# Priming four loop semaphores from the vector engine and shifting every wait on them by one, in a raw two-layer masked graph-attention kernel with layer norm

A Trainium2 kernel in raw Bass, reviewed for correctness before it was run.

## The reference

~~~python
import numpy as np
import jax
import jax.numpy as jnp
def _softmax(x, axis=-1):
    return jax.nn.softmax(x, axis=axis)
def _gelu(x):
    return jax.nn.gelu(x, approximate=True)
def _silu(x):
    return jax.nn.silu(x)
def _sigmoid(x):
    return jax.nn.sigmoid(x)
def _layernorm(x, axis=-1, eps=1e-05):
    m = jnp.mean(x, axis=axis, keepdims=True)
    v = jnp.var(x, axis=axis, keepdims=True)
    return (x - m) / jnp.sqrt(v + eps)
def _scatter_add(tgt, idx, src, axis=0):
    return tgt.at[idx].add(src)
def _segment_sum(src, seg, n):
    return jax.ops.segment_sum(src, seg, n)
kernel_name = 'mk_adj_resnorm_d2_adj_r2_d3a5c9'
def setup_inputs(seed: int=0):
    np.random.seed(seed)
    _w = jnp.asarray
    def _rec_inputs():
        import jax
        import jax.numpy as jnp
        _gk = jax.random.key(seed)
        x = -0.0002928 + 1 * jax.random.normal(jax.random.fold_in(_gk, 1), (2048, 256), jnp.float32)
        _a = jax.random.bernoulli(jax.random.fold_in(_gk, 2), 0.000976562, (2048, 2048))
        adj = _a
        return (x, adj)
    x, adj = _rec_inputs()
    def _L0_gnn_setup():
        import jax, jax.numpy as jnp
        import numpy as np
        N = 4096
        D = 256
        NEG = -1e+30
        key = jax.random.key(seed)
        ks = jax.random.split(key, 5)
        neuron_states = jax.random.normal(ks[0], (N, D), dtype=jnp.float32)
        adjacency = jax.random.bernoulli(ks[1], 0.05, (N, N))
        Wq = jax.random.normal(ks[2], (D, D), dtype=jnp.float32) / np.sqrt(D)
        Wk = jax.random.normal(ks[3], (D, D), dtype=jnp.float32) / np.sqrt(D)
        Wv = jax.random.normal(ks[4], (D, D), dtype=jnp.float32) / np.sqrt(D)
        return {'neuron_states': neuron_states, 'adjacency': adjacency, 'Wq': Wq, 'Wk': Wk, 'Wv': Wv}
    _L0_gnn_all = _L0_gnn_setup()
    _L0_gnn_in = {k: v for k, v in _L0_gnn_all.items() if k in ('Wq', 'Wk', 'Wv')}
    del _L0_gnn_all
    def _L1_gnn_setup():
        import jax, jax.numpy as jnp
        import numpy as np
        N = 4096
        D = 256
        NEG = -1e+30
        key = jax.random.key(seed)
        ks = jax.random.split(key, 5)
        neuron_states = jax.random.normal(ks[0], (N, D), dtype=jnp.float32)
        adjacency = jax.random.bernoulli(ks[1], 0.05, (N, N))
        Wq = jax.random.normal(ks[2], (D, D), dtype=jnp.float32) / np.sqrt(D)
        Wk = jax.random.normal(ks[3], (D, D), dtype=jnp.float32) / np.sqrt(D)
        Wv = jax.random.normal(ks[4], (D, D), dtype=jnp.float32) / np.sqrt(D)
        return {'neuron_states': neuron_states, 'adjacency': adjacency, 'Wq': Wq, 'Wk': Wk, 'Wv': Wv}
    _L1_gnn_all = _L1_gnn_setup()
    _L1_gnn_in = {k: v for k, v in _L1_gnn_all.items() if k in ('Wq', 'Wk', 'Wv')}
    del _L1_gnn_all
    return {'x': x, 'adj': adj, 'L0_gnn_Wq': _L0_gnn_in['Wq'], 'L0_gnn_Wk': _L0_gnn_in['Wk'], 'L0_gnn_Wv': _L0_gnn_in['Wv'], 'L1_gnn_Wq': _L1_gnn_in['Wq'], 'L1_gnn_Wk': _L1_gnn_in['Wk'], 'L1_gnn_Wv': _L1_gnn_in['Wv']}
def reference(x, adj, L0_gnn_Wq, L0_gnn_Wk, L0_gnn_Wv, L1_gnn_Wq, L1_gnn_Wk, L1_gnn_Wv):
    import jax
    import jax.numpy as jnp
    def _L0_gnn_ref(neuron_states, adjacency, Wq, Wk, Wv):
        import jax, jax.numpy as jnp
        import numpy as np
        N = 4096
        D = 256
        NEG = -1e+30
        q = neuron_states @ Wq.T
        k = neuron_states @ Wk.T
        v = neuron_states @ Wv.T
        mask = adjacency.T
        scores = jnp.where(mask, q @ k.T, NEG)
        attn = jax.nn.softmax(scores, axis=1)
        attn = jnp.where(mask, attn, 0.0)
        return attn @ v
    def _L1_gnn_ref(neuron_states, adjacency, Wq, Wk, Wv):
        import jax, jax.numpy as jnp
        import numpy as np
        N = 4096
        D = 256
        NEG = -1e+30
        q = neuron_states @ Wq.T
        k = neuron_states @ Wk.T
        v = neuron_states @ Wv.T
        mask = adjacency.T
        scores = jnp.where(mask, q @ k.T, NEG)
        attn = jax.nn.softmax(scores, axis=1)
        attn = jnp.where(mask, attn, 0.0)
        return attn @ v
    x = _layernorm(x + _L0_gnn_ref(x, adj, L0_gnn_Wq, L0_gnn_Wk, L0_gnn_Wv), axis=-1)
    x = _layernorm(x + _L1_gnn_ref(x, adj, L1_gnn_Wq, L1_gnn_Wk, L1_gnn_Wv), axis=-1)
    return x
_drawn_inputs = setup_inputs
def setup_inputs(seed=0):
    import zlib
    import numpy as np
    out = dict(_drawn_inputs(seed))
    spreads = {}
    factors = {}
    for name, (base, spread) in spreads.items():
        noise = np.random.default_rng([zlib.crc32(name.encode()), seed]).standard_normal(out[name].shape)
        drawn = base * np.exp(spread * noise) if base else spread * noise
        out[name] = jnp.asarray(drawn.astype(out[name].dtype))
    for name, factor in factors.items():
        out[name] = (out[name] * factor).astype(out[name].dtype)
    return out
~~~

## The kernel before

This version passed the check below.

~~~python
import concourse.bass as bass
from concourse import mybir
from contextlib import ExitStack
F32 = mybir.dt.float32
BF16 = mybir.dt.bfloat16
FP8 = mybir.dt.float8e4
U8 = mybir.dt.uint8
U32 = mybir.dt.uint32
ALU = mybir.AluOpType
ACT = mybir.ActivationFunctionType
AX = mybir.AxisListType.X
P = 128
N = 2048
D = 256
T = N // P
H = D // P
LAYERS = 2
EPS = 1e-5
TRUE_AS_FP8 = 2.0 ** -9
NO_EDGE = -(2.0 ** 100)
def build(nc, x, adj, wq, wk, wv, out):
    ctx = ExitStack()
    with ctx:
        def sb(name, shape, dt):
            return ctx.enter_context(nc.sbuf_tensor(name, shape, dt))
        def pb(name, shape, dt):
            return ctx.enter_context(nc.psum_tensor(name, shape, dt))
        def sem(name):
            return ctx.enter_context(nc.semaphore(name))
        X = [sb(f"X{n}", [P, T, D], F32) for n in range(LAYERS + 1)]
        A = sb("A", [P, T, N // 4], U32)
        W = sb("W", [P, LAYERS, 3, H, D], F32)
        M = sb("M", [P, LAYERS, H, D], F32)
        WvT = sb("WvT", [P, LAYERS, H, D], F32)
        ident = sb("ident", [P, P], F32)
        no_edge_ident = sb("no_edge_ident", [P, P], BF16)
        stage = sb("stage", [P, D], F32)
        xT = sb("xT", [P, H, N], F32)
        qT = sb("qT", [P, H, P], F32)
        not_adj = sb("not_adj", [P, T, P // 4], U32)
        top = sb("top", [P, 1], F32)
        neg_top = sb("neg_top", [P, 1], F32)
        has_edge = sb("has_edge", [P, 1], F32)
        total = sb("total", [P, 1], F32)
        inv = sb("inv", [P, 1], F32)
        inv2 = sb("inv2", [P, 1], F32)
        prob = sb("prob", [P, N], F32)
        probT = sb("probT", [P, T, P], F32)
        yT = sb("yT", [P, H, P], F32)
        stats = sb("stats", [P, 6], F32)
        hrow = sb("hrow", [P, D], F32)
        st = sb("st", [P, T, 6], F32)
        mean2, gap, m2, mean, gap2, m2e, var_out = (sb(n, [P, T], F32) for n in "mean2 gap m2 mean gap2 m2e var_out".split())
        var_eps = sb("var_eps", [P, T], F32)
        std = sb("std", [P, T], F32)
        rstd = sb("rstd", [P, T], F32)
        S = pb("S", [P, N], F32)
        psT = [pb(f"psT{n}", [P, 4, P], F32) for n in range(2)]
        psA = pb("psA", [P, H, D], F32)
        psB = pb("psB", [P, H, D], F32)
        names = ("x_in w_in a_in ident_set consts m_ps m_sb wv_ps wv_sb staged xt_ps xt_sb q_ps q_sb slab scored "
                 "topped neg_topped exped t_ps t_act t_dve y_ps y_sb o_ps res stat moments summed inved inv2ed "
                 "var_ready std_ready rstd_ready normed stored ln kept").split()
        s = {n: sem(n) for n in names}
        block = ctx.enter_context(nc.Block())
        @block.sync
        def _(eng):
            for L in range(LAYERS):
                for n, w in enumerate((wq[L], wk[L], wv[L])):
                    eng.dma_start(W[:, L, n, :, :], w.rearrange("(h p) d -> p h d", p=P)).then_inc(s["w_in"], 16)
            eng.dma_start(X[0][:, :, :], x.rearrange("(t p) d -> p t d", p=P)).then_inc(s["x_in"], 16)
            for c in range(4):
                eng.dma_start(A[:, 4 * c:4 * c + 4, :],
                              adj[512 * c:512 * c + 512, :].rearrange("(t p) n -> p t n", p=P)).then_inc(s["a_in"], 16)
            eng.wait_ge(s["normed"], LAYERS * T)
            eng.dma_start(out.rearrange("(t p) d -> p t d", p=P), X[LAYERS][:, :, :]).then_inc(s["stored"], 16)
            eng.wait_ge(s["stored"], 16)
        @block.gpsimd
        def _(eng):
            eng.memset(ident[:, :], 0.0).then_inc(s["ident_set"], 1)
            eng.memset(no_edge_ident[:, :], 0.0).then_inc(s["ident_set"], 1)
            eng.wait_ge(s["ident_set"], 2)
            eng.affine_select(out=ident[:, :], in_=ident[:, :], compare_op=ALU.not_equal, fill=1.0,
                              base=0, pattern=[[-1, P]], channel_multiplier=1).then_inc(s["consts"], 1)
            eng.affine_select(out=no_edge_ident[:, :], in_=no_edge_ident[:, :], compare_op=ALU.not_equal,
                              fill=NO_EDGE / TRUE_AS_FP8, base=0, pattern=[[-1, P]],
                              channel_multiplier=1).then_inc(s["consts"], 1)
            for L in range(LAYERS):
                if L == 0:
                    eng.wait_ge(s["x_in"], 16)
                else:
                    eng.wait_ge(s["normed"], L * T)
                with eng.Fori(0, T) as t:
                    if True:
                        eng.wait_ge(s["xt_ps"], t + L * T)
                    eng.tensor_copy(stage[:, :], X[L][:, bass.ds(t, 1), :].rearrange("p a d -> p (a d)")).then_inc(s["staged"], 1)
                with eng.Fori(0, T) as t:
                    eng.wait_ge(s["res"], t + (L * T + 1))
                    eng.tensor_copy(X[L + 1][:, bass.ds(t, 1), :].rearrange("p a d -> p (a d)"), hrow[:, :]).then_inc(s["kept"], 1)
        @block.scalar
        def _(act):
            for L in range(LAYERS):
                act.wait_ge(s["m_ps"], L + 1)
                act.activation(M[:, L, :, :], psA[:, :, :], ACT.Copy).then_inc(s["m_sb"], 1)
                act.wait_ge(s["wv_ps"], L + 1)
                act.activation(WvT[:, L, :, :], psB[:, :, :], ACT.Copy).then_inc(s["wv_sb"], 1)
            for L in range(LAYERS):
                with act.Fori(0, T) as t:
                    act.wait_ge(s["xt_ps"], t + (L * T + 1))
                    act.activation(xT[:, :, bass.ds(t * P, P)], psA[:, 0, :].rearrange("p (h n) -> p h n", h=H),
                                   ACT.Copy).then_inc(s["xt_sb"], 1)
                with act.Fori(0, T) as t:
                    act.wait_ge(s["q_ps"], t + (L * T + 1))
                    act.activation(qT[:, :, :], psA[:, 0, :].rearrange("p (h n) -> p h n", h=H),
                                   ACT.Copy).then_inc(s["q_sb"], 1)
                    act.wait_ge(s["neg_topped"], t + (L * T + 1))
                    act.activation(prob[:, :], S[:, :], ACT.Exp, bias=neg_top[:, :],
                                   accum_out=total[:, :]).then_inc(s["exped"], 1)
                    for g in (1, 3):
                        act.wait_ge(s["t_ps"], t * 4 + (L * T * 4 + g + 1))
                        act.activation(probT[:, 4 * g:4 * g + 4, :], psT[1][:, :, :], ACT.Copy).then_inc(s["t_act"], 1)
                    act.wait_ge(s["y_ps"], t + (L * T + 1))
                    act.activation(yT[:, :, :], psB[:, 0, :].rearrange("p (h n) -> p h n", h=H),
                                   ACT.Copy).then_inc(s["y_sb"], 1)
                act.wait_ge(s["var_ready"], L + 1)
                act.activation(std[:, :], var_out[:, :], ACT.Sqrt).then_inc(s["std_ready"], 1)
        @block.vector
        def _(dve):
            dve.wait_ge(s["a_in"], 64)
            for L in range(LAYERS):
                with dve.Fori(0, T) as t:
                    dve.tensor_scalar(not_adj[:, :, :], A[:, :, bass.ds(t * (P // 4), P // 4)], 0x01010101, None,
                                      ALU.bitwise_xor).then_inc(s["slab"], 1)
                    dve.wait_ge(s["scored"], t + (L * T + 1))
                    dve.reduce_max(top[:, :], S[:, :], axis=AX).then_inc(s["topped"], 1)
                    dve.wait_ge(s["topped"], t + (L * T + 1))
                    dve.tensor_scalar(neg_top[:, :], top[:, :], -1.0, None, ALU.mult).then_inc(s["neg_topped"], 1)
                    dve.tensor_scalar(has_edge[:, :], top[:, :], NO_EDGE / 2, None, ALU.is_gt).then_inc(s["moments"], 1)
                    dve.wait_ge(s["exped"], t + (L * T + 1))
                    dve.reciprocal(inv[:, :], total[:, :]).then_inc(s["inved"], 1)
                    dve.wait_ge(s["inved"], t + (L * T + 1))
                    dve.tensor_tensor(inv2[:, :], inv[:, :], has_edge[:, :], ALU.mult).then_inc(s["inv2ed"], 1)
                    for g in (0, 2):
                        dve.wait_ge(s["t_ps"], t * 4 + (L * T * 4 + g + 1))
                        dve.tensor_copy(probT[:, 4 * g:4 * g + 4, :], psT[0][:, :, :]).then_inc(s["t_dve"], 1)
                    dve.wait_ge(s["o_ps"], t + (L * T + 1))
                    if True:
                        dve.wait_ge(s["kept"], t + L * T)
                    dve.scalar_tensor_tensor(out=hrow[:, :], in0=psA[:, 1, :], scalar=inv2[:, :],
                                             in1=X[L][:, bass.ds(t, 1), :].rearrange("p a d -> p (a d)"),
                                             op0=ALU.mult, op1=ALU.add).then_inc(s["res"], 1)
                    dve.wait_ge(s["res"], t + (L * T + 1))
                    dve.bn_stats(stats[:, :], hrow[:, :]).then_inc(s["stat"], 1)
                    dve.wait_ge(s["stat"], t + (L * T + 1))
                    dve.tensor_copy(st[:, bass.ds(t, 1), :].rearrange("p a d -> p (a d)"), stats[:, :]).then_inc(s["summed"], 1)
                dve.wait_ge(s["summed"], T * (L + 1))
                dve.tensor_tensor(mean2[:, :], st[:, :, 1], st[:, :, 4], ALU.add).then_inc(s["ln"], 1)
                dve.tensor_tensor(gap[:, :], st[:, :, 1], st[:, :, 4], ALU.subtract).then_inc(s["ln"], 1)
                dve.tensor_tensor(m2[:, :], st[:, :, 2], st[:, :, 5], ALU.add).then_inc(s["ln"], 1)
                dve.wait_ge(s["ln"], 7 * L + 3)
                dve.tensor_scalar(mean[:, :], mean2[:, :], 0.5, None, ALU.mult).then_inc(s["ln"], 1)
                dve.scalar_tensor_tensor(out=gap2[:, :], in0=gap[:, :], scalar=0.25, in1=gap[:, :],
                                         op0=ALU.mult, op1=ALU.mult).then_inc(s["ln"], 1)
                dve.tensor_scalar(m2e[:, :], m2[:, :], 1.0 / D, EPS, ALU.mult, ALU.add).then_inc(s["ln"], 1)
                dve.wait_ge(s["ln"], 7 * L + 6)
                dve.tensor_tensor(var_eps[:, :], m2e[:, :], gap2[:, :], ALU.add).then_inc(s["ln"], 1)
                dve.wait_ge(s["ln"], 7 * L + 7)
                dve.tensor_copy(var_out[:, :], var_eps[:, :]).then_inc(s["var_ready"], 1)
                dve.wait_ge(s["std_ready"], L + 1)
                dve.reciprocal(rstd[:, :], std[:, :]).then_inc(s["rstd_ready"], 1)
                dve.wait_ge(s["rstd_ready"], L + 1)
                dve.wait_ge(s["kept"], T * (L + 1))
                with dve.Fori(0, T) as t:
                    xn = X[L + 1][:, bass.ds(t, 1), :].rearrange("p a d -> p (a d)")
                    dve.tensor_scalar(xn, xn, mean[:, bass.ds(t, 1)], rstd[:, bass.ds(t, 1)],
                                      ALU.subtract, ALU.mult).then_inc(s["normed"], 1)
        @block.tensor
        def _(pe):
            pe.wait_ge(s["w_in"], 16 * 3 * LAYERS)
            pe.wait_ge(s["consts"], 2)
            for L in range(LAYERS):
                if L > 0:
                    pe.wait_ge(s["m_sb"], L)
                for h in range(H):
                    for e in range(H):
                        last = nc.tensor.matmul(psA[:, h, :], W[:, L, 0, e, h * P:h * P + P], W[:, L, 1, e, :],
                                                start=(e == 0), stop=(e == H - 1))
                last.then_inc(s["m_ps"], 1)
                if L > 0:
                    pe.wait_ge(s["wv_sb"], L)
                for h in range(H):
                    for e in range(H):
                        last = nc.tensor.transpose(psB[:, h, e * P:e * P + P], W[:, L, 2, e, h * P:h * P + P],
                                                   ident[:, :])
                last.then_inc(s["wv_ps"], 1)
            for L in range(LAYERS):
                with pe.Fori(0, T) as t:
                    pe.wait_ge(s["staged"], t + (L * T + 1))
                    if L == 0:
                        pe.wait_ge(s["m_sb"], LAYERS)
                    pe.wait_ge(s["xt_sb"], t + L * T)
                    for h in range(H):
                        last = nc.tensor.transpose(psA[:, 0, h * P:h * P + P], stage[:, h * P:h * P + P], ident[:, :])
                    last.then_inc(s["xt_ps"], 1)
                pe.wait_ge(s["xt_sb"], T * (L + 1))
                with pe.Fori(0, T) as t:
                    pe.wait_ge(s["res"], t + L * T)
                    pe.wait_ge(s["slab"], t + (L * T + 1))
                    for h in range(H):
                        for e in range(H):
                            last = nc.tensor.matmul(psA[:, 0, h * P:h * P + P], M[:, L, e, h * P:h * P + P],
                                                    xT[:, e, bass.ds(t * P, P)], start=(e == 0), stop=(e == H - 1))
                    last.then_inc(s["q_ps"], 1)
                    for j in range(T):
                        nc.tensor.matmul(S[:, j * P:j * P + P], not_adj[:, j, :].bitcast(FP8), no_edge_ident[:, :],
                                         start=(j % 4 == 0), stop=False, skip_group_check=True)
                    pe.wait_ge(s["q_sb"], t + (L * T + 1))
                    for h in range(H):
                        for c in range(4):
                            last = nc.tensor.matmul(S[:, c * 512:c * 512 + 512], qT[:, h, :],
                                                    xT[:, h, c * 512:c * 512 + 512], start=False, stop=(h == H - 1),
                                                    skip_group_check=True)
                    last.then_inc(s["scored"], 1)
                    pe.wait_ge(s["exped"], t + (L * T + 1))
                    for g in range(4):
                        if g == 2:
                            pe.wait_ge(s["t_dve"], t * 2 + (L * T * 2 + 1))
                        if g == 3:
                            pe.wait_ge(s["t_act"], t * 2 + (L * T * 2 + 1))
                        for k in range(4):
                            j = 4 * g + k
                            last = nc.tensor.transpose(psT[g % 2][:, k, :], prob[:, j * P:j * P + P], ident[:, :])
                        last.then_inc(s["t_ps"], 1)
                    pe.wait_ge(s["t_dve"], t * 2 + (L * T * 2 + 2))
                    pe.wait_ge(s["t_act"], t * 2 + (L * T * 2 + 2))
                    for h in range(H):
                        for j in range(T):
                            last = nc.tensor.matmul(psB[:, 0, h * P:h * P + P], X[L][:, j, h * P:h * P + P],
                                                    probT[:, j, :], start=(j == 0), stop=(j == T - 1))
                    last.then_inc(s["y_ps"], 1)
                    pe.wait_ge(s["y_sb"], t + (L * T + 1))
                    for h in range(H):
                        last = nc.tensor.matmul(psA[:, 1, :], yT[:, h, :], WvT[:, L, h, :],
                                                start=(h == 0), stop=(h == H - 1))
                    last.then_inc(s["o_ps"], 1)
def kernel(**inputs):
    import numpy as np
    import concourse.bacc as bacc
    from concourse.bass_utils import run_bass_kernel_spmd as run
    nc = bacc.Bacc("TRN2", target_bir_lowering=False, num_devices=1)
    arrays, ap = {}, {}
    for name, value in inputs.items():
        a = np.ascontiguousarray(value)
        if a.dtype == np.bool_:
            a = a.view(np.uint32)
        arrays[f"in_{name}"] = a
        ap[name] = nc.dram_tensor(f"in_{name}", a.shape, mybir.dt.from_np(a.dtype), kind="ExternalInput").ap()
    out = nc.dram_tensor("out", (N, D), F32, kind="ExternalOutput").ap()
    w = {k: [ap[f"L{L}_gnn_W{k}"] for L in range(LAYERS)] for k in "qkv"}
    build(nc, ap["x"], ap["adj"], w["q"], w["k"], w["v"], out)
    return run(nc, [arrays], core_ids=[0]).results[0]["out"]
~~~

## The change

The kernel runs two layers of masked graph attention with a residual and a layer norm, using hand-placed semaphores across five engines. The change gives `xt_ps`, `xt_sb`, `res` and `kept` one starting credit each, posted by a small vector memset into scratch before the main loops. Every wait on those semaphores is raised by one. The first trip of each loop then takes the same kind of non-zero wait as all later trips, instead of a wait for zero.

~~~diff
--- before.py
+++ after.py
@@ -91,12 +91,12 @@
                 else:
                     eng.wait_ge(s["normed"], L * T)
                 with eng.Fori(0, T) as t:
                     if True:
-                        eng.wait_ge(s["xt_ps"], t + L * T)
+                        eng.wait_ge(s["xt_ps"], t + L * T + 1)
                     eng.tensor_copy(stage[:, :], X[L][:, bass.ds(t, 1), :].rearrange("p a d -> p (a d)")).then_inc(s["staged"], 1)
                 with eng.Fori(0, T) as t:
-                    eng.wait_ge(s["res"], t + (L * T + 1))
+                    eng.wait_ge(s["res"], t + (L * T + 1) + 1)
                     eng.tensor_copy(X[L + 1][:, bass.ds(t, 1), :].rearrange("p a d -> p (a d)"), hrow[:, :]).then_inc(s["kept"], 1)
         @block.scalar
         def _(act):
             for L in range(LAYERS):
@@ -105,9 +105,9 @@
                 act.wait_ge(s["wv_ps"], L + 1)
                 act.activation(WvT[:, L, :, :], psB[:, :, :], ACT.Copy).then_inc(s["wv_sb"], 1)
             for L in range(LAYERS):
                 with act.Fori(0, T) as t:
-                    act.wait_ge(s["xt_ps"], t + (L * T + 1))
+                    act.wait_ge(s["xt_ps"], t + (L * T + 1) + 1)
                     act.activation(xT[:, :, bass.ds(t * P, P)], psA[:, 0, :].rearrange("p (h n) -> p h n", h=H),
                                    ACT.Copy).then_inc(s["xt_sb"], 1)
                 with act.Fori(0, T) as t:
                     act.wait_ge(s["q_ps"], t + (L * T + 1))
@@ -125,8 +125,10 @@
                 act.wait_ge(s["var_ready"], L + 1)
                 act.activation(std[:, :], var_out[:, :], ACT.Sqrt).then_inc(s["std_ready"], 1)
         @block.vector
         def _(dve):
+            for n in ("xt_ps", "xt_sb", "res", "kept"):
+                dve.memset(stats[:, :], 0.0).then_inc(s[n], 1)
             dve.wait_ge(s["a_in"], 64)
             for L in range(LAYERS):
                 with dve.Fori(0, T) as t:
                     dve.tensor_scalar(not_adj[:, :, :], A[:, :, bass.ds(t * (P // 4), P // 4)], 0x01010101, None,
@@ -144,13 +146,13 @@
                         dve.wait_ge(s["t_ps"], t * 4 + (L * T * 4 + g + 1))
                         dve.tensor_copy(probT[:, 4 * g:4 * g + 4, :], psT[0][:, :, :]).then_inc(s["t_dve"], 1)
                     dve.wait_ge(s["o_ps"], t + (L * T + 1))
                     if True:
-                        dve.wait_ge(s["kept"], t + L * T)
+                        dve.wait_ge(s["kept"], t + L * T + 1)
                     dve.scalar_tensor_tensor(out=hrow[:, :], in0=psA[:, 1, :], scalar=inv2[:, :],
                                              in1=X[L][:, bass.ds(t, 1), :].rearrange("p a d -> p (a d)"),
                                              op0=ALU.mult, op1=ALU.add).then_inc(s["res"], 1)
-                    dve.wait_ge(s["res"], t + (L * T + 1))
+                    dve.wait_ge(s["res"], t + (L * T + 1) + 1)
                     dve.bn_stats(stats[:, :], hrow[:, :]).then_inc(s["stat"], 1)
                     dve.wait_ge(s["stat"], t + (L * T + 1))
                     dve.tensor_copy(st[:, bass.ds(t, 1), :].rearrange("p a d -> p (a d)"), stats[:, :]).then_inc(s["summed"], 1)
                 dve.wait_ge(s["summed"], T * (L + 1))
@@ -168,9 +170,9 @@
                 dve.tensor_copy(var_out[:, :], var_eps[:, :]).then_inc(s["var_ready"], 1)
                 dve.wait_ge(s["std_ready"], L + 1)
                 dve.reciprocal(rstd[:, :], std[:, :]).then_inc(s["rstd_ready"], 1)
                 dve.wait_ge(s["rstd_ready"], L + 1)
-                dve.wait_ge(s["kept"], T * (L + 1))
+                dve.wait_ge(s["kept"], T * (L + 1) + 1)
                 with dve.Fori(0, T) as t:
                     xn = X[L + 1][:, bass.ds(t, 1), :].rearrange("p a d -> p (a d)")
                     dve.tensor_scalar(xn, xn, mean[:, bass.ds(t, 1)], rstd[:, bass.ds(t, 1)],
                                       ALU.subtract, ALU.mult).then_inc(s["normed"], 1)
@@ -197,15 +199,15 @@
                 with pe.Fori(0, T) as t:
                     pe.wait_ge(s["staged"], t + (L * T + 1))
                     if L == 0:
                         pe.wait_ge(s["m_sb"], LAYERS)
-                    pe.wait_ge(s["xt_sb"], t + L * T)
+                    pe.wait_ge(s["xt_sb"], t + L * T + 1)
                     for h in range(H):
                         last = nc.tensor.transpose(psA[:, 0, h * P:h * P + P], stage[:, h * P:h * P + P], ident[:, :])
                     last.then_inc(s["xt_ps"], 1)
-                pe.wait_ge(s["xt_sb"], T * (L + 1))
+                pe.wait_ge(s["xt_sb"], T * (L + 1) + 1)
                 with pe.Fori(0, T) as t:
-                    pe.wait_ge(s["res"], t + L * T)
+                    pe.wait_ge(s["res"], t + L * T + 1)
                     pe.wait_ge(s["slab"], t + (L * T + 1))
                     for h in range(H):
                         for e in range(H):
                             last = nc.tensor.matmul(psA[:, 0, h * P:h * P + P], M[:, L, e, h * P:h * P + P],
~~~

## The check

The check is the build for the chip, then a run in the instruction-level simulator with its race detector on. The run must end, and the outputs must be finite and agree with the reference within bounds. The ways it can end:

A. it passes
B. a data race: two accesses to the same memory (SBUF, PSUM or DRAM) that nothing orders, a PSUM bank conflict among them
C. a semaphore race: a wait that different increments can meet, or an increment or clear that is not ordered with a wait and can change what the wait sees
D. deadlock or hang: instructions wait on each other for ever, whether the build finds the cycle, the simulator stops, or the run times out
E. NaN or inf turns up in an output or on the way
F. wrong values: finite, but they differ from the reference by more than the check allows
G. a read of memory that was never written or still holds another tile's data, or an access out of bounds
H. the build refuses the kernel: no space, an operand or instruction that the hardware rules do not allow, or a check of the builder such as low-precision accumulation
I. the chip stops the program with an error

## The review, before the run

The arithmetic, layouts and engine assignment are unchanged. What is new is four increments, nine shifted thresholds and four writes to `stats`.

**Completeness of the shift.** The old code has these waits on the four semaphores:
- `xt_ps`: GpSimd and ScalarE.
- `xt_sb`: two on TensorE.
- `res`: GpSimd, VectorE and TensorE.
- `kept`: two on VectorE, one in the loop and one before normalisation.

That makes nine, and all nine carry the extra `+ 1`. None is left at its old value, so no consumer runs a trip early.

**Counts.** Each semaphore ends at 1 + 2·16 = 33.
- The post-loop waits `T * (L + 1) + 1` ask for 17 and 33, on `xt_sb` and on `kept`. Both are reached exactly.
- ScalarE's last `xt_ps` wait is 15 + 17 + 1 = 33.
- GpSimd's last `res` wait is also 33.
- At L=1, t=0, GpSimd asks `xt_ps` for 17, TensorE asks `xt_sb` for 17 and `res` for 17, and VectorE asks `kept` for 17. Each is the credit plus the sixteen of layer 0.

**Deadlock.** The memsets come before `dve.wait_ge(s["a_in"], 64)` and wait for nothing, so every credit arrives. GpSimd's first `xt_ps >= 1` and TensorE's first `xt_sb >= 1` and `res >= 1` depend only on them. VectorE's first `kept >= 1` is met by its own earlier instruction. No cycle forms.

**Two incrementing engines on one semaphore.** `xt_ps` now takes VectorE and TensorE, `xt_sb` VectorE and ScalarE, `kept` VectorE and GpSimd. If the regular producer could post before the credit, a wait could be met by the wrong increment.
- `xt_ps`: TensorE's first post needs `staged >= 1`. GpSimd posts that only after it has seen `xt_ps >= 1`, which only the credit can supply.
- `xt_sb`: ScalarE's first post needs `xt_ps >= 2`, so TensorE has transposed. TensorE does so only after `xt_sb >= 1`.
- `kept`: GpSimd's first post needs `res >= 2`. That comes from the `scalar_tensor_tensor` that follows VectorE's `kept >= 1`.
- `res`: both sources are VectorE in program order, and TensorE's `res >= 1` precedes the `o_ps` that the first real post needs.

In every case the credit is ordered before the first real increment by a wait on that same semaphore.

**Reused buffers.** `stage`, `hrow`, `psA` and `xT` keep the same gating: value n+1 now means what n meant. Trips that used to wait for zero gain an edge and lose none. `psA[:, 0, :]` is still protected at the start by `m_sb >= LAYERS`, then by `xt_sb`, then by `res`.

**`stats`.** This buffer deserves the least trust. Four memsets write `stats[:, :]` back to back with no wait between them.
- They are write-after-write on one in-order engine, and nothing reads the buffer among them. The Trainium skill's VectorE page, under its DRAIN heading, measures stale same-engine reads after writes, which is a different hazard.
- A detector that demanded a semaphore even between same-engine writes would object here. The old code has no adjacent VectorE pair of this kind to show that it is accepted. TensorE's unsynchronised accumulations into `S` are the nearest precedent.
- The later `bn_stats` follows a wait on `res >= 2`, posted by a VectorE instruction issued after all four memsets. The kernel already relies on such in-order cover: `has_edge` is read after a wait on `inved`, not on `moments`.
- `bn_stats` writes all six columns before `tensor_copy` reads them, so the zeros never reach a result.

**Build.** `t + (L * T + 1) + 1` adds a constant to a register expression, and `t * 4 + (...)` already builds. The fp32 SBUF memset is ordinary, and no semaphore or tensor is added.

**Numerics.** The mask, exponent and layer norm are unchanged. No new read of unwritten memory appears.

Chances: A 0.70, B 0.15, C 0.09, D 0.02, E 0.005, F 0.01, G 0.005, H 0.02, I 0.00.

Forecast: A

## The result

The version failed with a data race.

~~~text
RaceCondition: Single-core race (core 0)
WRITE(stats) without proper synchronization with prior op WRITE(stats) which is DVE instruction #1, but this WRITE is only synchronized with DVE instructions through #0.
Prior Instruction I-247 : DVE Memset out=[dt.float32@stats_set:[[6, 128], [1, 6]]] mode=Const constant=0  update:S[xt_ps]++1
Current Instruction I-248 : DVE Memset out=[dt.float32@stats_set:[[6, 128], [1, 6]]] mode=Const constant=0  update:S[xt_sb]++1
~~~

## The repair

A later version passed the same check. Against the failing version:

~~~diff
--- before.py
+++ after.py
@@ -49,6 +49,7 @@
         yT = sb("yT", [P, H, P], F32)
         stats = sb("stats", [P, 6], F32)
         hrow = sb("hrow", [P, D], F32)
+        started = sb("started", [P, 4], F32)
         st = sb("st", [P, T, 6], F32)
         mean2, gap, m2, mean, gap2, m2e, var_out = (sb(n, [P, T], F32) for n in "mean2 gap m2 mean gap2 m2e var_out".split())
         var_eps = sb("var_eps", [P, T], F32)
@@ -126,8 +127,8 @@
                 act.activation(std[:, :], var_out[:, :], ACT.Sqrt).then_inc(s["std_ready"], 1)
         @block.vector
         def _(dve):
-            for n in ("xt_ps", "xt_sb", "res", "kept"):
-                dve.memset(stats[:, :], 0.0).then_inc(s[n], 1)
+            for c, n in enumerate(("xt_ps", "xt_sb", "res", "kept")):
+                dve.memset(started[:, c:c + 1], 0.0).then_inc(s[n], 1)
             dve.wait_ge(s["a_in"], 64)
             for L in range(LAYERS):
                 with dve.Fori(0, T) as t:
~~~

## Which parts matter

Each of these was run through the same check:

- only the part of the repair at lines 52 to 52 (from `st = sb("st", [P, T, 6], F32)`) of the failing version: failed with a data race, as before

## Why

The fault is in the two added lines at the head of the vector block: `for n in ("xt_ps", "xt_sb", "res", "kept"):` and `dve.memset(stats[:, :], 0.0).then_inc(s[n], 1)`. The four memsets serve only to carry an increment each. All four write the whole of `stats`, 6 columns on 128 partitions, and no wait stands between them.

They are the first instructions in the vector block. The first memset in list order raises `xt_ps`, and the second raises `xt_sb`. These are the two instructions in the message: `update:S[xt_ps]++1` is the prior one and `update:S[xt_sb]++1` the current one.

The message calls the prior write DVE instruction #1. It says the current write is synchronized with DVE only through #0. VectorE has executed no wait by then, so nothing it has waited for covers instruction #1. The two writes share every byte of `stats`, and the detector reports the pair. It does not take program order on VectorE as an order between two overlapping writes. The third and fourth memsets have the same form, but the run stops at the first pair.

The earlier version passed with VectorE writes back to back, such as those to `mean2`, `gap` and `m2`. Those go to different buffers. The normalising loop writes one slice of `X[L + 1]` per trip with no wait between trips, and those slices do not overlap either. TensorE accumulates many times into one bank without waits and also passed, so the detector does not treat those accumulations as it treats these memsets.

The repair adds `started = sb("started", [P, 4], F32)` and gives each memset its own column with `dve.memset(started[:, c:c + 1], 0.0).then_inc(s[n], 1)`. No two of the four writes now share a byte, so no pair needs an order. No other instruction touches `started`. This removes the overlap itself and does not merely hide it. It also takes the memsets off `stats`, which `bn_stats` writes later.

The declaration alone was run and failed with a data race as before. The redirected loop is therefore what cures the fault. The declaration is needed only because the loop names `started`; the loop without it was not run, and by the code the name would be undefined.

The shifted thresholds were left untouched by the repair, and the repaired version passed with them. The counts of 17 and 33 and the order of each credit before its semaphore's first regular increment therefore have nothing to do with the failure.

Two things are not settled. The report stops at the first pair, so it does not show whether the detector would also have objected to the last memset against the first `bn_stats`. By the code, VectorE's first `kept` wait, for 1, can be met only by the fourth memset and precedes that `bn_stats`. Nor is it shown whether keeping `stats` and adding `dve.wait_ge(s[n], 1)` after each memset would pass (not run).

## On a chip

On the code, this pair should do no harm on a chip. All four memsets store the same zeros, nothing reads `stats` among them, and `bn_stats` overwrites all of it after waits on `kept` and `res`. No chip run is shown; the Trainium skill's VectorE page measures stale data for same-engine reads after writes, not for equal writes after writes.

## The review in hindsight

The review found the right place and the right mechanism. It called `stats` the buffer that "deserves the least trust" and wrote that "A detector that demanded a semaphore even between same-engine writes would object here." It still chose A and gave B only 0.15.

The step that went wrong is the weight put on "They are write-after-write on one in-order engine, and nothing reads the buffer among them", supported by "TensorE's unsynchronised accumulations into `S` are the nearest precedent." Taken as grounds for a pass, both assume, unchecked, that program order on VectorE counts with the detector as order between overlapping writes, and that what is accepted for TensorE holds for VectorE.

The `has_edge` comparison was made for the later `bn_stats`, and there it fits: each stands behind a wait on a later VectorE increment, `inved` or `res`. It does not bear on the memsets among themselves, which stand behind no wait at all. The review itself noted that the passing kernel has no adjacent VectorE pair writing the same bytes. The unwaited neighbours, `mean2`, `gap` and `m2`, each have a buffer of their own. With that precedent missing, the suspicion was still open.

The counts, the completeness of the shift and the ordering of each credit before its first regular increment were right; the repaired version kept all of them and passed.

## What to carry to other kernels

When dummy instructions are added only to raise semaphores, check their destinations as carefully as their increments. Under this race detector, two VectorE writes to the same bytes with neither a wait nor an explicit drain between them are a data race even though they sit in one queue and store the same value. Give each dummy write bytes of its own. Do not carry over what the detector accepts from TensorE accumulations to VectorE writes.
